# A change to a kernel

A Trainium2 kernel in Tile for eight cores. Each change is traced through the code before it is run; then its result is given, and at the end why.

## The reference

~~~python
import numpy as np
import jax
import jax.numpy as jnp
def _softmax(x, axis=-1):
    return jax.nn.softmax(x, axis=axis)
def _gelu(x):
    return jax.nn.gelu(x, approximate=True)
def _silu(x):
    return jax.nn.silu(x)
def _sigmoid(x):
    return jax.nn.sigmoid(x)
def _layernorm(x, axis=-1, eps=1e-05):
    m = jnp.mean(x, axis=axis, keepdims=True)
    v = jnp.var(x, axis=axis, keepdims=True)
    return (x - m) / jnp.sqrt(v + eps)
def _scatter_add(tgt, idx, src, axis=0):
    return tgt.at[idx].add(src)
def _segment_sum(src, seg, n):
    return jax.ops.segment_sum(src, seg, n)
kernel_name = 'mk_prb_d1_jaxref_r8_40f6f4'
def setup_float32(seed: int=0):
    np.random.seed(seed)
    _w = jnp.asarray
    def _L0_attn_setup():
        import jax, jax.numpy as jnp
        import numpy as np
        import math
        B, S, E = (2, 256, 256)
        H, KVH = (32, 8)
        D = E // H
        THETA, SCALE = (10000.0, 1.0)
        def _rope_cos_sin(seq_len, dim):
            inv_freq = 1.0 / THETA ** (jnp.arange(0, dim, 2, dtype=jnp.float32) / dim)
            t = jnp.arange(seq_len, dtype=jnp.float32) / SCALE
            freqs = jnp.outer(t, inv_freq)
            emb = jnp.concatenate([freqs, freqs], -1)
            return (jnp.cos(emb)[None, :, None, :], jnp.sin(emb)[None, :, None, :])
        def _rotate_half(x):
            d = x.shape[-1] // 2
            return jnp.concatenate([-x[..., d:], x[..., :d]], axis=-1)
        def _apply_rope(x, cos, sin):
            return x * cos + _rotate_half(x) * sin
        key = jax.random.key(0)
        ks = jax.random.split(key, 5)
        sc = 0.02
        return {'x': jax.random.normal(ks[0], (B, S, E), jnp.float32), 'Wq': jax.random.normal(ks[1], (E, E), jnp.float32) * sc, 'Wk': jax.random.normal(ks[2], (KVH * D, E), jnp.float32) * sc, 'Wv': jax.random.normal(ks[3], (KVH * D, E), jnp.float32) * sc, 'Wo': jax.random.normal(ks[4], (E, E), jnp.float32) * sc}
    _L0_attn_in = _L0_attn_setup()
    def _L0_ffn_setup():
        import jax, jax.numpy as jnp
        import numpy as np
        E = 8
        TOP_K = 2
        D = 256
        F = 128
        FS = 256
        B, T = (2, 128)
        key = jax.random.key(0)
        ks = jax.random.split(key, 8)
        s = 0.02
        return {'x': jax.random.normal(ks[0], (B, T, D), dtype=jnp.float32), 'router_w': jax.random.normal(ks[1], (D, E), dtype=jnp.float32) * s, 'shared_gate': jax.random.normal(ks[2], (D, FS), dtype=jnp.float32) * s, 'shared_up': jax.random.normal(ks[3], (D, FS), dtype=jnp.float32) * s, 'shared_down': jax.random.normal(ks[4], (FS, D), dtype=jnp.float32) * s, 'w_gate': jax.random.normal(ks[5], (E, D, F), dtype=jnp.float32) * s, 'w_up': jax.random.normal(ks[6], (E, D, F), dtype=jnp.float32) * s, 'w_down': jax.random.normal(ks[7], (E, F, D), dtype=jnp.float32) * s}
    _L0_ffn_in = _L0_ffn_setup()
    _d = {'L0_attn_x': _L0_attn_in['x'], 'L0_attn_Wq': _L0_attn_in['Wq'], 'L0_attn_Wk': _L0_attn_in['Wk'], 'L0_attn_Wv': _L0_attn_in['Wv'], 'L0_attn_Wo': _L0_attn_in['Wo'], 'L0_ffn_router_w': _L0_ffn_in['router_w'], 'L0_ffn_shared_gate': _L0_ffn_in['shared_gate'], 'L0_ffn_shared_up': _L0_ffn_in['shared_up'], 'L0_ffn_shared_down': _L0_ffn_in['shared_down'], 'L0_ffn_w_gate': _L0_ffn_in['w_gate'], 'L0_ffn_w_up': _L0_ffn_in['w_up'], 'L0_ffn_w_down': _L0_ffn_in['w_down']}
    _x0 = _d['L0_attn_x']
    _d['L0_attn_x'] = jax.random.normal(jax.random.fold_in(jax.random.key(0), 1), (2, 1024, 256), dtype=_x0.dtype)
    del _x0
    return _d
def reference_float32(L0_attn_x, L0_attn_Wq, L0_attn_Wk, L0_attn_Wv, L0_attn_Wo, L0_ffn_router_w, L0_ffn_shared_gate, L0_ffn_shared_up, L0_ffn_shared_down, L0_ffn_w_gate, L0_ffn_w_up, L0_ffn_w_down):
    def _L0_attn_ref(x, Wq, Wk, Wv, Wo):
        import jax, jax.numpy as jnp
        import numpy as np
        import math
        B, S, E = (2, 256, 256)
        H, KVH = (32, 8)
        D = E // H
        THETA, SCALE = (10000.0, 1.0)
        def _rope_cos_sin(seq_len, dim):
            inv_freq = 1.0 / THETA ** (jnp.arange(0, dim, 2, dtype=jnp.float32) / dim)
            t = jnp.arange(seq_len, dtype=jnp.float32) / SCALE
            freqs = jnp.outer(t, inv_freq)
            emb = jnp.concatenate([freqs, freqs], -1)
            return (jnp.cos(emb)[None, :, None, :], jnp.sin(emb)[None, :, None, :])
        def _rotate_half(x):
            d = x.shape[-1] // 2
            return jnp.concatenate([-x[..., d:], x[..., :d]], axis=-1)
        def _apply_rope(x, cos, sin):
            return x * cos + _rotate_half(x) * sin
        b, s, _ = x.shape
        Q = (x @ Wq.T).reshape(b, s, H, D)
        K = (x @ Wk.T).reshape(b, s, KVH, D)
        V = (x @ Wv.T).reshape(b, s, KVH, D)
        cos, sin = _rope_cos_sin(s, D)
        Q = _apply_rope(Q, cos, sin)
        K = _apply_rope(K, cos, sin)
        rep = H // KVH
        K = jnp.repeat(K, rep, axis=2)
        V = jnp.repeat(V, rep, axis=2)
        scores = jnp.einsum('bqhd,bkhd->bhqk', Q, K) / math.sqrt(D)
        probs = jax.nn.softmax(scores, axis=-1)
        out = jnp.einsum('bhqk,bkhd->bqhd', probs, V).reshape(b, s, H * D)
        return out @ Wo.T
    def _L0_ffn_ref(x, router_w, shared_gate, shared_up, shared_down, w_gate, w_up, w_down):
        import jax, jax.numpy as jnp
        import numpy as np
        E = 8
        TOP_K = 2
        D = 256
        F = 128
        FS = 256
        B, T = (2, 128)
        Bx, Tx, Dx = x.shape
        N = Bx * Tx
        xf = x.reshape(N, Dx)
        shared = jax.nn.silu(xf @ shared_gate) * (xf @ shared_up) @ shared_down
        probs = jax.nn.softmax(xf @ router_w, axis=-1)
        topk_vals, topk_ids = jax.lax.top_k(probs, TOP_K)
        combine = jnp.zeros((N, E), dtype=xf.dtype).at[jnp.arange(N)[:, None], topk_ids].add(topk_vals)
        gated = jax.nn.silu(jnp.einsum('nd,edf->enf', xf, w_gate))
        up = jnp.einsum('nd,edf->enf', xf, w_up)
        y = jnp.einsum('enf,efd->end', gated * up, w_down)
        routed = jnp.einsum('ne,end->nd', combine, y)
        return (shared + routed).reshape(Bx, Tx, Dx)
    x = L0_attn_x
    xn = _layernorm(x, axis=-1)
    x = x + _L0_attn_ref(xn, L0_attn_Wq, L0_attn_Wk, L0_attn_Wv, L0_attn_Wo) + _L0_ffn_ref(xn, L0_ffn_router_w, L0_ffn_shared_gate, L0_ffn_shared_up, L0_ffn_shared_down, L0_ffn_w_gate, L0_ffn_w_up, L0_ffn_w_down)
    return x
_drawn_inputs = setup_float32
def setup_float32(seed=0):
    import zlib
    import numpy as np
    out = dict(_drawn_inputs(seed))
    spreads = {}
    factors = {'L0_attn_Wq': 8.0,
     'L0_attn_Wk': 8.0,
     'L0_attn_Wv': 8.0,
     'L0_attn_Wo': 8.0,
     'L0_ffn_router_w': 8.0,
     'L0_ffn_shared_gate': 3.371,
     'L0_ffn_shared_up': 3.324,
     'L0_ffn_shared_down': 3.324,
     'L0_ffn_w_gate': 8.0,
     'L0_ffn_w_up': 8.0,
     'L0_ffn_w_down': 8.0}
    for name, (base, spread) in spreads.items():
        noise = np.random.default_rng([zlib.crc32(name.encode()), seed]).standard_normal(out[name].shape)
        drawn = base * np.exp(spread * noise) if base else spread * noise
        out[name] = jnp.asarray(drawn.astype(out[name].dtype))
    for name, factor in factors.items():
        out[name] = (out[name] * factor).astype(out[name].dtype)
    return out
def setup_inputs():
    return {k: jnp.asarray(v).astype(jnp.bfloat16) for k, v in setup_float32(0).items()}
def reference(**inputs):
    out = reference_float32(**{k: v.astype(jnp.float32) for k, v in inputs.items()})
    return jax.tree.map(lambda v: v.astype(jnp.bfloat16), out)
~~~

## The kernel

This version passes the check below.

~~~python
import math
from contextlib import ExitStack
import numpy as np
import concourse.bass as bass
from concourse import mybir
BF = mybir.dt.bfloat16
F32 = mybir.dt.float32
I16 = mybir.dt.int16
I32 = mybir.dt.int32
ACT = mybir.ActivationFunctionType
ALU = mybir.AluOpType
AX = mybir.AxisListType
SCALE = 1.0 / math.sqrt(8.0)
EPS = 1e-5
SHIFT2 = 3.2 * 3.2 / 8.0
NB = 2
SB = 3
VW = 72
MW = 64 + VW
ALL = [list(range(8))]
COMPACT = (0, 1, 2, 4, 6, 8, 11, 13, 15)
def input_shard_spec():
    return {"L0_attn_x": ("core_a", ("core_b", "hbm"), None)}
def rope_table():
    inv = 1.0 / 10000.0 ** (np.arange(0, 8, 2, dtype=np.float32) / 8)
    fr = np.outer(np.arange(1024, dtype=np.float32), inv).astype(np.float32)
    emb = np.concatenate([fr, fr], -1).astype(np.float64)
    sin = np.sin(emb)
    sin[:, 0:4] *= -1.0
    t = np.concatenate([np.cos(emb), sin], -1).astype(np.float32)
    return np.ascontiguousarray(t.reshape(8, 128, 16).transpose(1, 0, 2).reshape(128, 128))
def kernel(tc, ins, outs):
    nc = tc.nc
    out = outs[0]
    x = ins["L0_attn_x"]
    tab = nc.inline_tensor(rope_table(), name="rope_tab")
    quarter = nc.sync.partition_id() % 4
    with (
        tc.sbuf_pool(name="cst", bufs=1) as cp,
        tc.sbuf_pool(name="wrk", bufs=2) as wp,
        ExitStack() as pools,
        ExitStack() as stack,
    ):
        first = ExitStack()
        pp = first.enter_context(tc.psum_pool(name="pp", bufs=7))
        pz = first.enter_context(tc.psum_pool(name="pz", bufs=1))
        stack.enter_context(tc.manual_schedule())
        wkv = cp.tile([128, 2, 128], BF, name="wkv")
        wq = cp.tile([128, 2, 256], BF, name="wq")
        nc.scalar.dma_start(out=wq[:], in_=ins["L0_attn_Wq"].rearrange("(c p) f -> p c f", p=128))
        nc.scalar.dma_start(out=wkv[:, 0, :], in_=ins["L0_attn_Wk"].rearrange("o (c f) -> (o c) f", c=2))
        nc.scalar.preload_act_table_set("exp_and_others")
        xk = cp.tile([128, 2, 256], BF, name="xk")
        nc.sync.dma_start(out=xk[:], in_=x[0].rearrange("(t p) f -> p t f", p=128))
        cs = cp.tile([128, 2, 16], F32, name="cs")
        nc.sync.dma_start(out=cs[:].rearrange("p t f -> p (t f)"), in_=tab[:, bass.ds(quarter * 32, 32)])
        nc.sync.dma_start(out=wkv[:, 1, :], in_=ins["L0_attn_Wv"].rearrange("o (c f) -> (o c) f", c=2))
        wo = cp.tile([128, 2, 256], BF, name="wo")
        rw = cp.tile([128, 2, 8], BF, name="rw")
        wg = cp.tile([128, 8, 2, 128], BF, name="wg")
        wu = cp.tile([128, 8, 2, 128], BF, name="wu")
        wd = cp.tile([128, 8, 256], BF, name="wd")
        sg = cp.tile([128, 2, 256], BF, name="sg")
        su = cp.tile([128, 2, 256], BF, name="su")
        sd = cp.tile([128, 2, 256], BF, name="sd")
        for w, src in (
            (rw, ins["L0_ffn_router_w"].rearrange("(c p) e -> p c e", p=128)),
            (wo, ins["L0_attn_Wo"].rearrange("(c p) f -> p c f", p=128)),
            (sg, ins["L0_ffn_shared_gate"].rearrange("(p c) f -> p c f", c=2)),
            (su, ins["L0_ffn_shared_up"].rearrange("(p c) f -> p c f", c=2)),
            (wg, ins["L0_ffn_w_gate"].rearrange("e (p c) f -> p e c f", c=2)),
            (wu, ins["L0_ffn_w_up"].rearrange("e (p c) f -> p e c f", c=2)),
        ):
            nc.sync.dma_start(out=w[:], in_=src)
        idb = cp.tile([128, 128], BF, name="idb")
        nc.gpsimd.memset(idb[:], 0.0)
        nc.gpsimd.affine_select(
            out=idb[:], in_=idb[:], compare_op=ALU.not_equal, fill=1.0, base=0, pattern=[[-1, 128]], channel_multiplier=1
        )
        wz = cp.tile([128, 512], BF, name="wz")
        nc.vector.memset(wz[:], 0.0)
        ones = cp.tile([128, 128], BF, name="ones")
        nc.vector.memset(ones[:], 1.0)
        power = cp.tile([128, 1], F32, name="power")
        nc.vector.memset(power[:], -0.5)
        Kp = cp.tile([128, 8, 2, 4, 32], BF, name="Kp")
        Qp = cp.tile([128, 2, 4, 2, 4, 32], BF, name="Qp")
        Va = cp.tile([128, 8 * VW + 32], BF, name="Va")
        Vv = Va[:, 0 : 8 * VW].rearrange("p (k v) -> p k v", v=VW)
        msg = cp.tile([128, 2, MW], BF, name="msg")
        gath = cp.tile([128, 8, 2, MW], BF, name="gath")
        nc.vector.memset(Kp[:].rearrange("p a b c d -> p (a b c d)"), 0.0)
        nc.vector.memset(Qp[:, 0].rearrange("p b c d e -> p (b c d e)"), 0.0)
        nc.vector.memset(Kp[:, :, :, :, 8:9].rearrange("p a b c d -> p (a b c) d"), -1.0)
        nc.gpsimd.memset(msg[:].rearrange("p k v -> p (k v)"), 1.0)
        nc.gpsimd.memset(Va[:, 8 * VW :], 0.0)
        fin = [cp.tile([128, 256], BF, name=f"fin{t}") for t in range(2)]
        flags = cp.tile([1, 16], BF, name="flags")
        nc.gpsimd.memset(flags[:], 0.0)
        WT = cp.tile([128, 2, 384], BF, name="WT")
        wj = cp.tile([128, 128], F32, name="wj")
        wsq = cp.tile([128, 1], F32, name="wsq")
        bm = cp.tile([128, 8], F32, name="bm")
        bmw = cp.tile([128, 8], BF, name="bmw")
        kss = cp.tile([128, 2, 8], F32, name="kss")
        stats = cp.tile([128, 2, 6], F32, name="stats")
        mv = cp.tile([128, 2, 2], F32, name="mv")
        rstd = cp.tile([128, 2, 1], F32, name="rstd")
        csr = cp.tile([128, 2, 16], F32, name="csr")
        xc = cp.tile([128, 2, 256], BF, name="xc")
        xT = cp.tile([128, 2, 2, 128], BF, name="xT")
        KT = cp.tile([128, 8, 2, 128], BF, name="KT")
        QC = cp.tile([128, 512], BF, name="QC")
        QT = [[cp.tile([128, 4, 512], BF, name=f"QT{t}{h}") for h in range(2)] for t in range(2)]
        nc.gpsimd.memset(QT[0][0][:].rearrange("p g f -> p (g f)"), 0.0)
        def warm(w, n, cols=512):
            for _ in range(n):
                nc.tensor.matmul(w[:, 0:cols], lhsT=wz[:, 0:128], rhs=wz[:, 0:cols], start=True, stop=True)
        def rope(eng, dsts, src, c, tmp):
            shape = list(src.shape)
            cc = c[:, :, 0:8].unsqueeze(2).broadcast_to(shape)
            lo = c[:, :, 8:12].unsqueeze(2).broadcast_to(shape[:3] + [4])
            hi = c[:, :, 12:16].unsqueeze(2).broadcast_to(shape[:3] + [4])
            eng.tensor_tensor(tmp[0], src, cc, ALU.mult)
            eng.tensor_tensor(tmp[1][:, :, :, 0:4], src[:, :, :, 4:8], lo, ALU.mult)
            eng.tensor_tensor(tmp[1][:, :, :, 4:8], src[:, :, :, 0:4], hi, ALU.mult)
            for d in dsts:
                eng.tensor_tensor(d, tmp[0], tmp[1], ALU.add)
        ownk = cp.tile([128, 2, 64], F32, name="ownk")
        ownq = cp.tile([128, 3, 128], F32, name="ownq")
        def own_project(po, t, c0, c1):
            for ic in range(2):
                nc.tensor.matmul(po, lhsT=xT[:, t, ic, :], rhs=WT[:, ic, c0:c1], start=ic == 0, stop=ic == 1)
        def k_slots(k0, n):
            return Kp[:, k0 : k0 + n].rearrange("p k h g s -> p k (h g) s")[:, :, :, 0:8]
        def k_rope(eng, t):
            tk = wp.tile([128, 2, 1, 8, 8], F32, name="tk")
            m = msg[:, t : t + 1, 0:64].rearrange("p k (j d) -> p k j d", d=8)
            rope(eng, [k_slots(t, 1), m], ownk[:, t : t + 1, :].rearrange("p k (j d) -> p k j d", d=8), csr[:, t : t + 1, :], [tk[:, 0], tk[:, 1]])
        def k_transpose(pt, k0, n):
            for k in range(n):
                for h in range(2):
                    nc.tensor.transpose(pt[:, k, h, :], Kp[:, k0 + k, h].rearrange("p g s -> p (g s)"), idb[:])
        def k_trans(k0, n=2):
            pt = pm.tile([128, n, 2, 128], BF, name="ptk", tag="m")
            k_transpose(pt, k0, n)
            nc.vector.tensor_copy(KT[:, k0 : k0 + n].rearrange("p k h t -> p (k h t)"), pt[:].rearrange("p k h t -> p (k h t)"))
        poq = {}
        def q_src(t, h):
            return poq[t, h] if (t, h) in poq else ownq[:, 2 * t + h - 1, :]
        def q_project():
            pt = pm.tile([128, 3, 128], F32, name="pq3", tag="m")
            for n in range(3):
                t, h = divmod(n + 1, 2)
                own_project(pt[:, n, :], t, 256 * h, 256 * h + 128)
            nc.vector.tensor_copy(ownq[:], pt[:])
        def fill(n):
            warm(pm.tile([128, 512], F32, name="fill", tag="m"), n)
        def wq1_prep():
            pt = pm.tile([128, 256], BF, name="pw1", tag="m")
            wq_transpose(1, pt, 0)
            wq_copy(nc.vector.tensor_copy, 1, pt, 0)
        def q_dst(t, h):
            return Qp[:, t, :, h].rearrange("p r g s -> p g r s")
        def q_shift(t, h, sq=None):
            if sq is None:
                sq = wp.tile([128, 16, 8], F32, name="sq")
                s3 = q_src(t, h).rearrange("p (h d) -> p h d", d=8)
                nc.vector.tensor_tensor(sq[:], s3, s3, ALU.mult)
            q2 = wp.tile([128, 16], F32, name="q2")
            nc.vector.tensor_reduce(q2[:], sq[:], AX.X, ALU.add)
            pr = wp.tile([128, 4, 4], BF, name="pr")
            nc.vector.tensor_tensor(
                pr[:], q2[:].rearrange("p (j r) -> p j r", r=4), kss[:, t, h * 4 : h * 4 + 4].unsqueeze(2).broadcast_to([128, 4, 4]), ALU.mult
            )
            nc.vector.tensor_scalar(q_dst(t, h)[:, :, :, 8].bitcast(I16), pr[:].bitcast(I16), 0.5, float(0x1FBD), ALU.mult, ALU.add)
        def q_rope(t, h):
            tq = wp.tile([128, 2, 4, 4, 8], F32, name="tq")
            c = csr[:, t : t + 1, :].broadcast_to([128, 4, 16])
            rope(nc.vector, [q_dst(t, h)[:, :, :, 0:8]], q_src(t, h).rearrange("p (j r d) -> p j r d", r=4, d=8), c, [tq[:, 0], tq[:, 1]])
        def q_trans(t, h):
            pt = pm.tile([128, 4, 128], BF, name="ptq", tag="m")
            for r in range(4):
                nc.tensor.transpose(pt[:, r, :], Qp[:, t, r, h].rearrange("p g s -> p (g s)"), idb[:])
            q = wp.tile([128, 4, 128], BF, name="qall")
            nc.vector.tensor_copy(q[:], pt[:])
            for g in range(4):
                gs = slice(32 * g, 32 * g + 32)
                nc.sync.dma_start(out=QT[t][h][gs, g, :], in_=q[gs].rearrange("p r q -> p (r q)"))
        zt = pz.tile([128, 512], F32, name="zt")
        def bank(name, dtype=F32):
            return pp.tile([128, 512 if dtype == F32 else 1024], dtype, name=name, tag="b")
        def wq_copy(eng, oc, pt, o):
            eng(WT[:, :, oc * 256 : oc * 256 + 128], pt[:, o : o + 256].rearrange("p (c o) -> p c o", c=2))
        def wkv_copy(eng, n, pt):
            eng(WT[:, :, 128 + n * 64 : 192 + n * 64], pt[:, 0:128].rearrange("p (o c) -> p c o", c=2))
        def wq_transpose(oc, pt, o):
            for ic in range(2):
                nc.tensor.transpose(pt[:, o + ic * 128 : o + ic * 128 + 128], wq[:, oc, ic * 128 : ic * 128 + 128], idb[:])
        def center(t):
            nc.vector.bn_stats(stats[:, t, :], xk[:, t])
            nc.vector.bn_aggr(mv[:, t, :], stats[:, t, :])
            nc.vector.tensor_scalar(xc[:, t, :], xk[:, t, :], mv[:, t, 0:1], None, ALU.subtract)
        def x_transpose(t, pt):
            for ic in range(2):
                nc.tensor.transpose(pt[:, ic * 128 : ic * 128 + 128], xc[:, t, ic * 128 : ic * 128 + 128], idb[:])
            nc.scalar.copy(xT[:, t].rearrange("p a b -> p (a b)"), pt[:, 0:256])
        def scales(t):
            nc.gpsimd.tensor_scalar(rstd[:, t], mv[:, t, 1:2], EPS, None, ALU.add)
            nc.gpsimd.tensor_tensor(rstd[:, t], rstd[:, t], power[:, 0:1], ALU.pow)
            nc.gpsimd.tensor_scalar(csr[:, t], cs[:, t], rstd[:, t], None, ALU.mult)
        exchange = ExitStack()
        cc = exchange.enter_context(tc.collective(replica_groups=ALL, shared_outs=[gath[:]], sems=1))
        (recv,) = cc.sems
        pwk, pwq = bank("pwk", BF), bank("pwq", BF)
        px = [bank("px0", BF), bank("px1", BF)]
        poq0 = bank("poq0")
        pok = [bank("pok0"), bank("pok1")]
        poq[0, 0] = poq0[:, 0:128]
        warm(zt, 6)
        nc.tensor.transpose(pwk[:, 0:128], wkv[:, 0, :], idb[:])
        wkv_copy(nc.scalar.copy, 0, pwk)
        wq_transpose(0, pwq, 0)
        wq_copy(nc.scalar.copy, 0, pwq, 0)
        nc.vector.tensor_reduce(bm[:], idb[:].rearrange("p (g d) -> p g d", d=16), AX.X, ALU.add)
        center(0)
        scales(0)
        x_transpose(0, px[0])
        center(1)
        scales(1)
        nc.vector.tensor_tensor(wj[:], wkv[:, 0, :], wkv[:, 0, :], ALU.mult)
        nc.vector.tensor_reduce(wsq[:], wj[:], AX.X, ALU.add)
        nc.vector.tensor_scalar(bmw[:], bm[:], wsq[:], SHIFT2, ALU.mult, ALU.mult)
        warm(zt, 1)
        own_project(pok[0][:, 0:192], 0, 0, 192)
        own_project(poq[0, 0], 0, 0, 128)
        nc.scalar.copy(ownk[:, 0], pok[0][:, 128:192])
        sq0 = wp.tile([128, 16, 8], F32, name="sq")
        nc.scalar.activation(sq0[:].rearrange("p h d -> p (h d)"), pok[0][:, 0:128], ACT.Square)
        pws, pwv = bank("pws"), bank("pwv", BF)
        x_transpose(1, px[1])
        nc.tensor.matmul(pws[:, 0:8], lhsT=ones[:], rhs=bmw[:], start=True, stop=True)
        nc.tensor.transpose(pwv[:, 0:128], wkv[:, 1, :], idb[:])
        wkv_copy(nc.scalar.copy, 1, pwv)
        own_project(pok[1][:, 0:64], 1, 128, 192)
        nc.scalar.copy(ownk[:, 1], pok[1][:, 0:64])
        for t in range(2):
            nc.vector.tensor_scalar(kss[:, t, :], pws[:, 0:8], rstd[:, t], rstd[:, t], ALU.mult, ALU.mult)
        q_shift(0, 0, sq0)
        k_rope(nc.gpsimd, 0)
        q_rope(0, 0)
        k_rope(nc.vector, 1)
        pov = bank("pov")
        for t in range(2):
            own_project(pov[:, t * 64 : t * 64 + 64], t, 192, 256)
            v = msg[:, t, 64:MW].rearrange("p (j s) -> p j s", s=9)[:, :, 0:8]
            nc.scalar.activation(v, pov[:, t * 64 : t * 64 + 64].rearrange("p (j d) -> p j d", d=8), ACT.Copy, scale=rstd[:, t, :])
        pk0, pq = bank("pk0", BF), [bank("pqa", BF), bank("pqb", BF)]
        for h in range(2):
            nc.tensor.transpose(pk0[:, h * 128 : h * 128 + 128], Kp[:, 0, h].rearrange("p g s -> p (g s)"), idb[:])
        nc.scalar.copy(KT[:, 0].rearrange("p h t -> p (h t)"), pk0[:, 0:256])
        warm(zt, 2)
        for r in range(4):
            nc.tensor.transpose(pq[r // 2][:, r % 2 * 128 : r % 2 * 128 + 128], Qp[:, 0, r, 0].rearrange("p g s -> p (g s)"), idb[:])
        warm(zt, 1)
        nc.vector.tensor_copy(QC[:, 0:256], pq[0][:, 0:256])
        nc.scalar.copy(QC[:, 256:512], pq[1][:, 0:256])
        for g in range(4):
            gs = slice(32 * g, 32 * g + 32)
            nc.sync.dma_start(out=QT[0][0][gs, g, :], in_=QC[gs])
        nc.sync.dma_start(out=wd[:], in_=ins["L0_ffn_w_down"].rearrange("e p f -> p e f"))
        nc.sync.dma_start(out=sd[:], in_=ins["L0_ffn_shared_down"].rearrange("(c p) f -> p c f", p=128))
        del poq[0, 0]
        first.close()
        psc = pools.enter_context(tc.psum_pool(name="psc", bufs=SB, reuse_waits="tile"))
        pacc = pools.enter_context(tc.psum_pool(name="pacc", bufs=1, reuse_waits="tile"))
        pm = pools.enter_context(tc.psum_pool(name="pm", bufs=1, reuse_waits="tile"))
        inc = cc.remote_dma_broadcast_einops(
            gath[:].rearrange("p r k f -> p r (k f)"), msg[:].rearrange("p k f -> p (k f)"), remote_sem=recv, repeat="R p f -> S p R f"
        )
        cc.wait_inc(recv, inc, acquire=[gath[:]])
        exchange.close()
        nc.gpsimd.tensor_copy(Vv[:, 0:2], msg[:, :, 64:MW])
        others = {}
        for eng in (nc.gpsimd, nc.vector):
            p = eng.partition_id()
            others[eng] = [(p // 4) * 4 + (p + i) % 4 for i in range(1, 4)]
        wop = cp.tile([128, 2, 2, 128], BF, name="wop")
        def wo_split():
            for oc in range(2):
                nc.gpsimd.tensor_copy(wop[:, oc].rearrange("o e (k d) -> o k e d", d=8), wo[:, oc, :].rearrange("o (k e d) -> o k e d", e=2, d=8))
        def clear():
            nc.gpsimd.memset(Qp[:, 1].rearrange("p b c d e -> p (b c d e)"), 0.0)
            for h in range(2):
                nc.gpsimd.memset(QT[1][h][:].rearrange("p g f -> p (g f)"), 0.0)
        nc.gpsimd.memset(QT[0][1][:].rearrange("p g f -> p (g f)"), 0.0)
        def unpack_k():
            for i, s in enumerate(others[nc.vector]):
                k0 = 2 + 2 * i
                src = gath[:, bass.ds(s, 1), :, 0:64].rearrange("p o k (j d) -> p (o k) j d", d=8)
                nc.vector.tensor_copy(k_slots(k0, 2), src)
        def unpack_v():
            for i, s in enumerate(others[nc.gpsimd]):
                k0 = 2 + 2 * i
                nc.gpsimd.tensor_copy(Vv[:, k0 : k0 + 2], gath[:, bass.ds(s, 1), :, 64:MW].rearrange("p o k f -> p (o k) f"))
        wsr = cp.tile([128, 8], F32, name="wsr")
        res = cp.tile([128, 2, 256], F32, name="res")
        xn = cp.tile([128, 2, 256], BF, name="xn")
        xnT = cp.tile([128, 2, 256], BF, name="xnT")
        comb = cp.tile([128, 2, 8], BF, name="comb")
        cb = cp.tile([128, 8, 256], BF, name="cb")
        cdram = nc.dram_tensor("comb_rows", [8, 256], BF)
        hT = cp.tile([128, 10, 256], BF, name="hT")
        WoT = cp.tile([128, 2, 256], BF, name="WoT")
        WoP = cp.tile([128, 2, 256], BF, name="WoP")
        negm = cp.tile([128, 2, 1], F32, name="negm")
        xeT = cp.tile([128, 2, 2, 128], BF, name="xeT")
        def norm():
            for t in range(2):
                nc.gpsimd.tensor_scalar(xn[:, t, :], xk[:, t, :], mv[:, t, 0:1], rstd[:, t, :], ALU.subtract, ALU.mult)
        def ffn_prep():
            pt = pm.tile([128, 2, 2, 128], BF, name="ptx", tag="m")
            for ic in range(2):
                for t in range(2):
                    nc.tensor.transpose(pt[:, ic, t, :], xn[:, t].rearrange("p (f c) -> p c f", c=2)[:, ic, :], idb[:])
            nc.vector.tensor_copy(xnT[:].rearrange("p a b -> p (a b)"), pt[:].rearrange("p a b c -> p (a b c)"))
        def router_prep():
            nc.vector.tensor_scalar(negm[:], mv[:, :, 0:1], -1.0, None, ALU.mult)
            pt = pm.tile([128, 2, 2, 128], BF, name="ptx", tag="m")
            for t in range(2):
                for ic in range(2):
                    nc.tensor.transpose(pt[:, t, ic, :], xk[:, t, ic * 128 : ic * 128 + 128], idb[:])
            nc.vector.tensor_copy(xeT[:], pt[:])
        def router():
            pr = pm.tile([128, 3, 8], F32, name="prt", tag="m")
            for ic in range(2):
                nc.tensor.matmul(pr[:, 2, :], lhsT=ones[:], rhs=rw[:, ic, :], start=ic == 0, stop=ic == 1)
            for t in range(2):
                for ic in range(2):
                    nc.tensor.matmul(pr[:, t, :], lhsT=xeT[:, t, ic, :], rhs=rw[:, ic, :], start=ic == 0, stop=ic == 1)
            nc.vector.tensor_copy(wsr[:], pr[:, 2, :])
            lg = wp.tile([128, 2, 8], F32, name="lg")
            for t in range(2):
                nc.vector.scalar_tensor_tensor(lg[:, t], wsr[:], negm[:, t, :], pr[:, t, :], ALU.mult, ALU.add)
            nc.vector.tensor_tensor(lg[:], lg[:], rstd[:].broadcast_to([128, 2, 8]), ALU.mult)
            m8 = wp.tile([128, 2, 8], F32, name="m8")
            for t in range(2):
                nc.vector.max(m8[:, t], lg[:, t])
            dl = wp.tile([128, 2, 8], F32, name="dl")
            nc.vector.tensor_tensor(dl[:], lg[:], m8[:, :, 0:1].broadcast_to([128, 2, 8]), ALU.subtract)
            mk = wp.tile([128, 2, 8], F32, name="mk")
            for t in range(2):
                nc.vector.tensor_scalar(mk[:, t], lg[:, t], m8[:, t, 1:2], 0.5, ALU.is_ge, ALU.mult)
            return dl, mk
        routed = []
        def router_exp():
            dl, mk = routed.pop()
            pe = wp.tile([128, 2, 8], F32, name="pe")
            nc.scalar.activation(pe[:], dl[:], ACT.Exp)
            routed.append((pe, mk))
        def router_b():
            pe, mk = routed.pop()
            sm = wp.tile([128, 2], F32, name="sm")
            nc.vector.tensor_reduce(sm[:], pe[:], AX.X, ALU.add)
            rs = wp.tile([128, 2], F32, name="rs")
            nc.vector.reciprocal(rs[:], sm[:])
            for t in range(2):
                nc.vector.scalar_tensor_tensor(comb[:, t, :], pe[:, t], rs[:, t : t + 1], mk[:, t], ALU.mult, ALU.mult)
        def spread():
            for t in range(2):
                nc.sync.dma_start(out=cdram[:, t * 128 : t * 128 + 128].rearrange("e p -> p e"), in_=comb[:, t, :])
            nc.sync.dma_start(out=cb[:], in_=cdram[:, :].unsqueeze(0).broadcast_to([128, 8, 256]))
        def ffn_block(b):
            pg = pm.tile([128, 2, 256], F32, name="pg", tag="m")
            for n, (w, s) in enumerate(((wg, sg), (wu, su))):
                for ic in range(2):
                    l = w[:, b, ic, :] if b < 8 else s[:, ic, (b - 8) * 128 : (b - 8) * 128 + 128]
                    nc.tensor.matmul(pg[:, n, :], lhsT=l, rhs=xnT[:, ic, :], start=ic == 0, stop=ic == 1)
            th = wp.tile([128, 256], F32, name="th")
            nc.scalar.activation(th[:], pg[:, 0, :], ACT.Tanh, scale=0.5)
            a = wp.tile([128, 256], F32, name="ag")
            nc.vector.scalar_tensor_tensor(a[:], th[:], 1.0, pg[:, 0, :], ALU.add, ALU.mult)
            if b >= 8:
                nc.vector.scalar_tensor_tensor(hT[:, b, :], a[:], 0.5, pg[:, 1, :], ALU.mult, ALU.mult)
                return
            h = wp.tile([128, 256], F32, name="hh")
            nc.vector.tensor_tensor(h[:], a[:], pg[:, 1, :], ALU.mult)
            nc.gpsimd.tensor_tensor(hT[:, b, :], h[:], cb[:, b, :], ALU.mult)
        downs = {}
        def ffn_down(t, b0, b1):
            if b0 == 0:
                downs[t] = pm.tile([128, 256], F32, name="py", tag="m")
            py = downs[t]
            for i in range(b0, b1):
                b = (i + 8) % 10
                w = wd[:, b, :] if b < 8 else sd[:, b - 8, :]
                nc.tensor.matmul(py[:], lhsT=hT[:, b, t * 128 : t * 128 + 128], rhs=w, start=i == 0, stop=i == 9)
            if b1 == 10:
                nc.vector.tensor_tensor(res[:, t, :], py[:], xk[:, t, :], ALU.add)
        def wo_prep():
            pt = pm.tile([128, 2, 2, 128], BF, name="ptw", tag="m")
            for fc in range(2):
                for oc in range(2):
                    nc.tensor.transpose(pt[:, fc, oc, :], wo[:, oc, fc * 128 : fc * 128 + 128], idb[:])
            nc.vector.tensor_copy(WoT[:].rearrange("p a b -> p (a b)"), pt[:].rearrange("p a b c -> p (a b c)"))
        def wo_prep_split():
            pt = pm.tile([128, 2, 2, 128], BF, name="ptv", tag="m")
            for e in range(2):
                for oc in range(2):
                    nc.tensor.transpose(pt[:, e, oc, :], wop[:, oc, e, :], idb[:])
            nc.vector.tensor_copy(WoP[:].rearrange("p a b -> p (a b)"), pt[:].rearrange("p a b c -> p (a b c)"))
        units = [(0, 0, None), (0, 1, None), (1, None, 0), (1, None, 1)]
        aT = cp.tile([128, 2, 2, 128], BF, name="aT")
        good = cp.tile([128, 4, 16], BF, name="good")
        state = {}
        def misc(shape, dtype, name, last):
            if not last:
                return pm.tile(shape, dtype, name=name, tag="m")
            n = int(np.prod(shape[1:]))
            full = psc.tile([128, NB * 512 * (2 if dtype == BF else 1)], dtype, name=name, tag="sc")
            v = full[0 : shape[0], 0:n]
            return v.rearrange("p (a b c) -> p a b c", b=shape[2], c=shape[3]) if len(shape) == 4 else v
        def finish_a(u, acc):
            ab = wp.tile([128, 4, 128], BF, name="ab")
            f = acc[:].rearrange("p (r q) -> p r q", r=4)
            for r in range(0, 4, 2):
                nc.vector.tensor_copy(ab[:, r : r + 2], f[:, r : r + 2])
            state[u] = ab
        def finish_b(u, check, last=False):
            ab = state[u]
            pt = misc([128, 4, 4, 32], BF, "pta", last)
            for r in range(4):
                nc.tensor.transpose(pt[:, r].rearrange("p g s -> p (g s)"), ab[:, r, :], idb[:])
            rd = wp.tile([128, 4, 4], F32, name="rd")
            nc.vector.reciprocal(rd[:], pt[:, :, :, 8])
            at = wp.tile([128, 4, 4, 8], BF, name="at")
            if units[u][2] is None:
                nc.vector.tensor_tensor(
                    at[:].rearrange("p g r d -> p r g d"), pt[:, :, :, 0:8], rd[:].unsqueeze(3).broadcast_to([128, 4, 4, 8]), ALU.mult
                )
            else:
                av = at[:].rearrange("p a b d -> p (a b) d").rearrange("p (h g j) d -> p h j g d", h=2, g=4)
                for h in range(2):
                    nc.vector.tensor_tensor(
                        av[:, h],
                        pt[:, 2 * h : 2 * h + 2, :, 0:8],
                        rd[:, 2 * h : 2 * h + 2].unsqueeze(3).broadcast_to([128, 2, 4, 8]),
                        ALU.mult,
                    )
            state[u] = at
            if check:
                clamped = wp.tile([128, 4, 4], F32, name="clamped")
                nc.vector.tensor_scalar(clamped[:], pt[:, :, :, 8], 1e-30, 1e30, ALU.max, ALU.min)
                nc.vector.tensor_tensor(good[:, u, :].rearrange("p (r g) -> p r g", g=4), clamped[:], pt[:, :, :, 8], ALU.is_equal)
        def finish_c(u, last=False):
            t, h, part = units[u]
            p2 = misc([128, 128], BF, "pta2", last)
            nc.tensor.transpose(p2[:], state.pop(u)[:].rearrange("p g r d -> p (g r d)"), idb[:])
            nc.vector.tensor_copy(aT[:, t, h if part is None else part, :], p2[:])
        def flag():
            pf = misc([128, 64], F32, "pf", True)
            nc.tensor.matmul(pf[:], lhsT=ones[:], rhs=good[:].rearrange("p a b -> p (a b)"), start=True, stop=True)
            gm = wp.tile([128, 1], F32, name="gm")
            nc.vector.tensor_reduce(gm[:], pf[:], AX.X, ALU.min)
            nc.vector.tensor_scalar(flags[:, 0:1], gm[0:1], 127.5, None, ALU.is_lt)
        def project(u, last):
            t, h, part = units[u]
            po = misc([128, 256], F32, "pop", last)
            if part is None:
                for h in range(2):
                    nc.tensor.matmul(po[:], lhsT=aT[:, t, h, :], rhs=WoT[:, h, :], start=h == 0, stop=h == 1)
                rows = slice(0, 128)
            else:
                rows = slice(64 * part, 64 * part + 64)
                for e in range(2):
                    nc.tensor.matmul(
                        po[rows], lhsT=aT[:, t, part, 64 * e : 64 * e + 64], rhs=WoP[:, e, :], start=e == 0, stop=e == 1, tile_position=(0, 64 * part)
                    )
            nc.vector.tensor_tensor(fin[t][rows, 0:256], po[rows], res[rows, t, :], ALU.add)
        sending = {}
        def ready(u):
            t, h, part = units[u]
            rows = slice(0, 128) if part is None else slice(64 * part, 64 * part + 64)
            block = ExitStack()
            shared = [every[t][rows]] + ([votes[:]] if u == 3 else [])
            cc = block.enter_context(tc.collective(replica_groups=ALL, shared_outs=shared, sems=len(shared)))
            sending[u] = block, cc, rows
        def send(u):
            t = units[u][0]
            block, cc, rows = sending.pop(u)
            recv = cc.sems[0]
            if u == 3:
                voted = cc.remote_dma_broadcast_einops(votes[:], flags[:], remote_sem=cc.sems[1], repeat="R p f -> S p R f")
            inc = cc.remote_dma_broadcast_einops(every[t][rows], fin[t][rows], remote_sem=recv, repeat="R p f -> S p R f")
            cc.wait_inc(recv, inc, acquire=[every[t][rows]])
            if u == 3:
                cc.wait_inc(cc.sems[1], voted, acquire=[votes[:]])
            block.close()
            o = out[:, :, :].flatten().rearrange("(r t p f) -> t p r f", t=2, p=128, f=256)[t][rows]
            nc.sync.dma_start(out=o, in_=every[t][rows])
        def attention(extra, compact):
            acc = {}
            pbuf = {}
            def chunk(m, i, hooks):
                u, kt = divmod(m, 8)
                t, h, part = units[u]
                s = psc.tile([128, NB, 512], F32, name="s", tag="sc")
                if part is None:
                    for n in range(2):
                        g = 2 * i + n
                        gs = slice(32 * g, 32 * g + 32) if m in compact else slice(0, 128)
                        q = QC[gs] if m in compact and u == 0 else QT[t][h][gs, g, :]
                        nc.tensor.matmul(s[:, n, :], lhsT=KT[gs, kt, h, :], rhs=q, start=True, stop=True)
                else:
                    for g in range(4):
                        q = QT[t][i][:, g, :].rearrange("p (r q) -> p r q", r=4)[:, :, 64 * part : 64 * part + 64]
                        nc.tensor.matmul(s[:, g // 2, g % 2 * 256 : g % 2 * 256 + 256], lhsT=KT[:, kt, i, :], rhs=q, start=True, stop=True)
                for f in hooks:
                    f()
                p = wp.tile([128, NB, 512], BF, name="pexp", bufs=6)
                nc.scalar.activation(p[:].rearrange("p a b -> p (a b)"), s[:].rearrange("p a b -> p (a b)"), ACT.Exp, scale=SCALE)
                pbuf[m, i] = p
            def pv(m):
                u, kt = divmod(m, 8)
                t, h, part = units[u]
                if kt == 0:
                    acc[u] = pacc.tile([128, 512], F32, name="acc", tag="acc")
                last = 0 if part is None else 1
                for i in range(last + 1):
                    if m == 31 and i:
                        warm(misc([128, 512], F32, "w31", True), 2)
                    for g in range(4):
                        c = kt * VW + (4 * (h if part is None else i) + g) * 9
                        if part is None:
                            o, p = acc[u][32 * g : 32 * g + 32, :], pbuf[m, g // 2][:, g % 2, :]
                        else:
                            o = acc[u][32 * g : 32 * g + 32, 256 * i : 256 * i + 256]
                            p = pbuf[m, i][:, g // 2, g % 2 * 256 : g % 2 * 256 + 256]
                        nc.tensor.matmul(o, lhsT=Va[:, c : c + 32], rhs=p, start=kt == 0 and i == 0, stop=kt == 7 and i == last, tile_position=(0, 32 * g))
                if kt == 7:
                    finish_a(u, acc.pop(u))
            for m in range(32):
                for i, pos in enumerate("ab"):
                    chunk(m, i, extra.get((m, pos + "0"), ()))
                    for f in extra.get((m, pos), ()):
                        f()
                if m:
                    pv(m - 1)
            pv(31)
            warm(misc([128, 512], F32, "wend", True), 2)
        every = [cp.tile([128, 8, 256], BF, name=f"every{t}") for t in range(2)]
        votes = cp.tile([1, 8, 16], BF, name="votes")
        extra = {}
        def add(m, pos, *fs):
            extra.setdefault((m, pos), []).extend(fs)
        def each(f, *args):
            return [lambda a=a: f(*a) for a in args]
        k_trans(1, 1)
        add(0, "b", *each(fill, (1,)))
        add(1, "a", *each(fill, (3,)))
        add(1, "b", unpack_k, unpack_v, norm, clear, wo_split, *each(k_trans, (2,)))
        add(2, "a", *each(k_trans, (4,)))
        add(2, "b", *each(k_trans, (6,)))
        add(3, "a", wq1_prep)
        add(3, "b", q_project)
        add(4, "a", *each(q_shift, (0, 1)))
        add(4, "b", *each(q_rope, (0, 1)))
        add(5, "a", router_prep)
        add(5, "b", *each(q_trans, (0, 1)))
        add(6, "a", ffn_prep)
        add(6, "b", lambda: routed.append(router()))
        add(7, "a", router_exp, *each(q_shift, (1, 0)))
        add(7, "b", router_b, spread, *each(q_rope, (1, 0)))
        add(8, "b", *each(q_shift, (1, 1)))
        add(9, "b", *each(q_rope, (1, 1)))
        add(10, "a", *each(finish_b, (0, True)))
        add(10, "b", *each(q_trans, (1, 0)))
        add(12, "a", *each(finish_c, (0,)))
        add(12, "b", *each(q_trans, (1, 1)))
        add(18, "b", wo_prep)
        add(20, "b", wo_prep_split)
        add(18, "a", *each(finish_b, (1, True)))
        add(20, "a", *each(finish_c, (1,)))
        blocks = (8, 9, 11, 13, 14, 15, 16, 17, 19, 21)
        for i, m in enumerate(blocks):
            add(m, "a0", *each(ffn_block, ((i + 8) % 10,)))
        for t in range(2):
            for i in range(5):
                n = 45 + 5 * t + i
                add(n // 2, "ab"[n % 2], *each(ffn_down, (t, 2 * i, 2 * i + 2)))
        add(25, "b", *each(ready, (1,)))
        add(27, "b", *each(project, (1, False)), *each(send, (1,)))
        add(28, "a", *each(finish_b, (2, True)), *each(ready, (2,)))
        add(28, "b", *each(finish_c, (2,)))
        add(29, "a", *each(project, (2, False)))
        add(29, "b", *each(send, (2,)))
        add(31, "a", *each(ready, (3,)))
        attention(extra, COMPACT)
        finish_b(3, True, True)
        finish_c(3, True)
        flag()
        project(3, True)
        send(3)
        stack.close()
        bad = cp.tile([1, 1], I32, name="bad")
        nc.vector.tensor_reduce(bad[:], votes[:, :, 0:1], AX.XY, ALU.max)
        redo = nc.values_load(bad[0:1, 0:1], min_val=0, max_val=1)
        with tc.If(redo > 0, preferred_fallthrough_block=False):
            for t in range(2):
                for h in range(2):
                    for g in range(4):
                        for r in range(4):
                            s = psc.tile([128, NB, 512], F32, name="smax", tag="sc")
                            for n in range(2):
                                nc.tensor.matmul(
                                    s[:, n, :],
                                    lhsT=QT[t][h][32 * g : 32 * g + 8, g, r * 128 : r * 128 + 128],
                                    rhs=KT[32 * g : 32 * g + 8, 4 * n : 4 * n + 4, h, :],
                                    start=True,
                                    stop=True,
                                )
                            nc.vector.tensor_reduce(Qp[:, t, r, h, g, 8:9], s[:, 0:2].rearrange("p a b -> p (a b)"), AX.X, ALU.max)
                for h in range(2):
                    q_trans(t, h)
            redo_extra = {}
            for u in range(3):
                redo_extra[8 * u + 9, "b"] = [lambda u=u: (finish_b(u, False), finish_c(u))]
            attention(redo_extra, ())
            finish_b(3, False)
            finish_c(3)
            for u in range(1, 4):
                project(u, False)
                ready(u)
                send(u)
~~~

## The check

Each version is built for the chip and then run in the instruction-level simulator with its race detector on. The run must end, and the outputs must be finite and agree with the reference within bounds. A version can fail by a data race, a semaphore race, a deadlock, NaN or inf, wrong values, a read of memory that it has not written, or a refusal by the build. The simulator fills memory that was never written with NaN and refuses most reads of bytes that still belong to an earlier tile. Tile gives a tile its slot at its first write; tiles of one tag take their slots in the order in which the code first writes them, while other ready work may be reordered; a deadlock over slots is found when the kernel is built. The race detector takes semaphore waits and drains, with what follows from them, as order. Queue order serves between TensorE's matmuls and transposes, except in the row-tile case below; on another engine it does not order a compute instruction's write after an earlier compute instruction's read, whatever the distance. It also counts as data races, when nothing orders them, two engines on one PSUM bank and 32-partition quadrant, reads included; two matmuls from different row tiles of one tiling mode into one bank and quadrant; and two Pool instructions in which different Q7 cores both read or both write the same 16 partitions, the cores being counted from each operand's start partition. A wait on an engine's compute instruction covers its earlier compute instructions. Most reads of SBUF or PSUM bytes last written under another tensor's name are refused, padding included.

## Change 1, to the kernel above

~~~diff
--- before.py
+++ after.py
@@ -12,7 +12,7 @@
 AX = mybir.AxisListType
 SCALE = 1.0 / math.sqrt(8.0)
 EPS = 1e-5
-SHIFT2 = 3.2 * 3.2 / 8.0
+SHIFT2 = 3000.0
 NB = 2
 SB = 3
 VW = 72
~~~

### Trace

1. The diff has one hunk. `SHIFT2 = 3.2 * 3.2 / 8.0` (1.28) becomes `3000.0`. It is an immediate of one instruction, `nc.vector.tensor_scalar(bmw[:], bm[:], wsq[:], SHIFT2, ALU.mult, ALU.mult)`. No shape, tag, bank, semaphore or address changes. The values in `bmw`, `pws`, `kss`, `pr` and slot 8 of `Qp` change.

2. Is `bmw` still representable? `wsq` holds the sum of squares of half a Wk row: 128 × 0.16² ≈ 3.3. Times 3000 gives about 9,800, well inside bf16. The all-ones matmul adds 16 partitions per head, so `pws` is about 52.4 × 3000 ≈ 157,000 in fp32. Nothing overflows here.

3. Does the square-root bit trick survive? `q2` is about 52 and `kss` about 157,000, so `pr` is about 8.2e6. Half its bf16 bits plus `0x1FBD` gives a positive bf16 near 2,870. The int16 result stays in range, so slot 8 is finite. The old value was about 59.

4. What do the scores become? `Kp[..., 8:9]` is -1.0, so every score is q·k minus about 2,870. A typical |q||k| is about 52, far less than that. After `scale=SCALE` (0.3536) the exponent argument is near -1,015. More generally, the shift is sqrt(3000) ≈ 55 times |q| times the Frobenius norm of Wk's head. Rotation preserves the norm of k, and k can exceed that Frobenius norm only modestly for a 256-wide normalized row. No key can therefore cancel the shift.

5. The smallest fp32 subnormal is near exp(-103). Every `pexp` value is therefore zero: at m=0, at a middle trip such as m=12, and at m=31. For unit 0, `pv` adds eight zero products per strip, and `acc` is 0 in the value columns and in the sum column alike. The ones in V supply no positive denominator, because p itself is zero.

6. Does the code guard the division? At (10,"a") `finish_b(0, True)` runs `nc.vector.reciprocal(rd[:], pt[:, :, :, 8])` on exact zeros and yields inf. The next multiply is `pt[:, :, :, 0:8]` by `rd`, 0 × inf, which is NaN in `at`. The clamp comes afterwards and is written to `clamped`; `rd` never reads it. The clamp protects the vote and leaves the quotient alone.

7. Does the vote see the fault? `clamped` is 1e-30 and the denominator 0, so `is_equal` gives 0 in `good`. `pf` is 0, below 127.5, so `flags[0]` is 1. The vote is finite. All cores receive it, `bad` is 1, and every core enters the `tc.If`. There is no split branch that could deadlock the collectives.

8. Could the second pass mend the outputs? `smax` multiplies only the 8 real dimensions, reduces 1,024 keys, and overwrites slot 8 of `Qp`. Its row tiles change with g, but each g takes a new `psc` tile, and a slot is reused only after its VectorE reduction. `q_trans` rewrites all four `QT` tiles inside their zeroed surroundings. With `compact` empty, the matmuls read all 128 rows, and the other rows hold zeros. The maximum key then gives an exponent near 0, so denominators are positive.

9. Do stale NaNs survive? `acc` restarts with `start=True`. `ab`, `at` and both halves of `aT` are rewritten. `project(1)`, `project(2)` and `project(3)` rewrite both `fin` tiles; `res` never held attention values. `every` and the DRAM output are sent again. The final outputs would be finite and close to the reference, as bf16 rounding of the maximum cancels in the normalization.

10. Are the repeated sends a race? Each goes through a fresh `tc.collective` naming `every` and `votes` as shared outputs, and each is waited on with `cc.wait_inc`. The read of `votes` for `bad` precedes the branch. The printed lines show no new unordered access.

11. Weighing: inf in `rd` and NaN in `at` at m=10 are certain on every schedule. They also reach `fin[t]` and the first DRAM store before the redo. The recovery path looks sound, so final wrong values are unlikely. The verdict turns on whether a non-finite intermediate counts, and the stated failure covers NaN or inf met on the way. The forecast is failure at the unguarded reciprocal of a zero denominator; the main doubt is a check that looks only at final outputs, where the redo would rescue the run.

Verdict before the run: it produces NaN or inf (chance of passing: 39 in 100).

### Result

The version produced NaN or inf.

~~~text
concourse.bass_interp.WorkerFailure: Worker process crashed during simulation: 1 (exit code 1), 2 (exit code 1), 3 (exit code 1), 4 (exit code 1), 5 (exit code 1), 6 (exit code 1), 7 (exit code 1), 8 (exit code 1)
Worker 1 raised bass_rust.NonfiniteError: rd_643 has 16384 nonfinite elements, 100%
(The other workers' errors are in this exception's `raised`, and on stderr.)
~~~

## Trying a fix

Step 6 found this fault: `rd_643`, 100% non-finite on worker 1, is `finish_b`'s `rd`. The repair must divide by a bounded denominator while the vote still sees the raw zero. Clamping first, in every call, serves both and keeps 3000.0; `router_b` divides by at least 1.

~~~diff
--- before.py
+++ after.py
@@ -433,5 +433,7 @@
                 nc.tensor.transpose(pt[:, r].rearrange("p g s -> p (g s)"), ab[:, r, :], idb[:])
             rd = wp.tile([128, 4, 4], F32, name="rd")
-            nc.vector.reciprocal(rd[:], pt[:, :, :, 8])
+            clamped = wp.tile([128, 4, 4], F32, name="clamped")
+            nc.vector.tensor_scalar(clamped[:], pt[:, :, :, 8], 1e-30, 1e30, ALU.max, ALU.min)
+            nc.vector.reciprocal(rd[:], clamped[:])
             at = wp.tile([128, 4, 4, 8], BF, name="at")
             if units[u][2] is None:
@@ -450,6 +452,4 @@
             state[u] = at
             if check:
-                clamped = wp.tile([128, 4, 4], F32, name="clamped")
-                nc.vector.tensor_scalar(clamped[:], pt[:, :, :, 8], 1e-30, 1e30, ALU.max, ALU.min)
                 nc.vector.tensor_tensor(good[:, u, :].rearrange("p (r g) -> p r g", g=4), clamped[:], pt[:, :, :, 8], ALU.is_equal)
         def finish_c(u, last=False):
~~~

A zero denominator now gives `rd` = 1e30, and 0 × 1e30 is 0, so the first pass stays finite. `good` still compares the clamped value with the raw zero, so every core votes for the redo, whose measured maxima give positive denominators. The clamp adds no tag or bank. The risk is the `tc.If` body, which now executes: a race in its matmuls or repeated sends may have been hidden. Its printed order looks sound, so passing is likelier. Chance of passing: 77 in 100.

The patched version passed the check.

The run confirms that the clamp cures the non-finite quotient with 3000.0 kept, in the simulator; the patched version was not run on a chip. Since the first pass leaves every denominator zero by the arithmetic, the pass also rests on the redo. The patch moves the clamp ahead of the reciprocal and adds it to the redo's calls. With 3000.0 the attention output of the first pass is discarded: the redo alone supplies the attention result. `router_b` needs no mending.

## Why change 1 failed

The deciding rule is the check's refusal of a non-finite intermediate that a later instruction reads, here `rd` in the multiply, even one that is overwritten later. Before the change the shift near 59 kept the denominators positive, so the reciprocal needed no clamp. With the clamp first, `good` in the first pass still compares against the raw zero, so the vote hides no error there. The redo calls `finish_b` with `check` false, so there the clamp would quiet a zero denominator without a vote. By the printed code, a chip would overwrite the non-finite values in the redo, so only the checker objects, and the clamp in the first pass changes no final value.

The trace in hindsight. The forecast was right, decided by steps 5 and 6. Step 3 has one false number, "a positive bf16 near 2,870": that is the exact root. The bits of 8.2e6, about 19,195, halved plus 8,125 give about 17,722, which is bf16 2,976, so step 4's "near -1,015" is about -1,052. The conclusion is unchanged. Step 4's "only modestly" was not computed; cancelling would need |k| near 400, against at most about 48 for a normalized row. The result settles step 11's doubt: the run stops at `rd`, before the redo. Step 10 is wrong in two details: only unit 3's collective names `votes`, and `cc.wait_inc` itself holds nothing; this core's later reads and writes of the buffers in `acquire=` wait for the count. The pass of the patched version bears out the recovery that steps 8 to 10 conclude, in the simulator, with finite first-pass values in place of NaN.

To carry over. When a softmax shift constant changes, compute the largest exponent after scaling against the fp32 floor, and where the sum can reach zero check that a guard sits before the reciprocal and not only before the vote, even where a later redo would overwrite the result.
